# A change to a kernel

A Trainium2 kernel in raw Bass. Each change is traced through the code before it is run; then its result is given, and at the end why.

## The inputs

The reference program's inputs, by name, type and shape:

~~~text
x: float32 [4, 1024, 256]
ctx_2048: float32 [4, 64, 512]
L0_attn_w_qkva: float32 [256, 768]
L0_attn_gamma: float32 [256]
L0_xattn_Wq: float32 [256, 1024]
L0_xattn_Wkv: float32 [512, 2048]
L0_xattn_null_kv: float32 [2, 64]
L0_xattn_Wout: float32 [1024, 256]
L0_xattn_ln_scale: float32 [256]
L0_xattn_ln_bias: float32 [256]
L0_ffn_w_gate: float32 [1024, 256]
L0_ffn_w_up: float32 [1024, 256]
L0_ffn_w_down: float32 [256, 1024]
~~~

## The kernel

This version passes the check below. Parts that the changes do not touch are left out, as marked.

~~~python
from contextlib import ExitStack
import concourse.bass as bass
from concourse import mybir
F32 = mybir.dt.float32
F32R = mybir.dt.float32r
BF16 = mybir.dt.bfloat16
I16 = mybir.dt.int16
ALU = mybir.AluOpType
ACT = mybir.ActivationFunctionType
AX = mybir.AxisListType
P = 128
MAGIC = 12582912.0
QMAX = 127.0
CLIP = 1e-5
def decoder_layer(nc, x, ctx_in, w_qkva, gamma, Wq, Wkv, null_kv, Wout, ln_scale, ln_bias,
                  w_gate, w_up, w_down, out):
    B, N, D = x.shape
    MK, CTX = ctx_in.shape[1:]
    INNER = Wq.shape[1]
    DH = null_kv.shape[1]
    H = INNER // DH
    FI = w_gate.shape[0]
    T = B * N // P
    TB = N // P
    KD = D // P
    GT = 4
    GN = GT * P
    NG = T // GT
    HC = INNER // P
    J = MK + 1
    HB = H // 2
    CC = CTX // P
    FC = FI // P
    BM = B * MK
# ... lines 35 to 37 left out
    with ExitStack() as stack:
        def sbuf(name, shape, dt=F32):
            return stack.enter_context(nc.sbuf_tensor(name, shape, dt))
        def sem(name):
            return stack.enter_context(nc.semaphore(name))
        psum = stack.enter_context(nc.psum_tensor("psum", [P, 8, 512], F32))
        def bank(b, n=512):
            return psum[:, b, 0:n]
        def banks(b, n):
            return psum[:, b:b + n, :]
        xs = sbuf("xs", [P, T, D])
        VW = sbuf("VW", [P, B, HC, D])
        NR = P
# ... lines 51 to 93 left out
        with ExitStack() as early:
            region_w = early.enter_context(nc.sbuf_tensor("region_w", [P, KD * B * H * MK], F32))
            region_a = early.enter_context(nc.sbuf_tensor("region_a", [P, GT * D + 4 * KD * GN], F32))
            w1hi = early.enter_context(nc.sbuf_tensor("w1hi", [P, KD, 3 * D], F32R))
            w1lo = early.enter_context(nc.sbuf_tensor("w1lo", [P, KD, 3 * D], F32R))
            xT1hi = early.enter_context(nc.sbuf_tensor("xT1hi", [P, 2, KD, GN], F32R))
            xT1lo = early.enter_context(nc.sbuf_tensor("xT1lo", [P, 2, KD, GN], F32R))
            region_b = early.enter_context(nc.sbuf_tensor("region_b", [P, 2048 + 9216], F32))
# ... lines 102 to 107 left out
        def carve(region, spec):
            views, at = {}, 0
            for name, n in spec:
                views[name] = region[:, at:at + n]
                at += n
            assert at <= region.shape[1], (at, region.shape)
            return views
        GD = GT * D
# ... lines 116 to 129 left out
        wv = f["wv"].rearrange("p (k n) -> p k n", k=CC)
# ... lines 131 to 133 left out
        ctxThi = xT1hi_flat[:, 0:CC * BM].rearrange("p (k n) -> p k n", k=CC)
        kvwhi = xT1hi_flat[:, CC * BM:].rearrange("p (r k n) -> p r k n", r=2, k=CC)
        kvwlo = xT1lo_flat[:, 0:CC * BM].rearrange("p (r k n) -> p r k n", r=2, k=CC)
        ctxTlo = xT1lo_flat[:, CC * BM:].rearrange("p (k n) -> p k n", k=CC)
        kvT = f["kvT"].rearrange("p (r n) -> p r n", r=4)
        yTs = f["kvT"].rearrange("p (t d) -> p t d", t=GT)
        COPIED = 5
        WHOLE = 4
        def slot_of(h):
            return h - h % 4 + 2 * (h % 2) + (h % 4) // 2
        vw_flat = VW[:, :, :, :].rearrange("p b c n -> p (b c n)")
        wk = vw_flat[:, 0:CC * INNER].rearrange("p (k n) -> p k n", k=CC)
        wqT = vw_flat[:, CC * INNER:CC * INNER + HC * D].rearrange("p (c n) -> p c n", c=HC)
        xn1 = [a["xn"].rearrange("p (t d) -> p t d", t=GT),
               vw_flat[:, B * HC * D - GD:].rearrange("p (t d) -> p t d", t=GT)]
        WN = FI * D // P
# ... lines 150 to 175 left out
        wk_loaded = sem("wk_loaded")
        wv_loaded = sem("wv_loaded")
        null_loaded = sem("null_loaded")
        ln_loaded = sem("ln_loaded")
        FFN_LOADS = (16 * KD, 16 * KD, 16 * FC)
# ... lines 181 to 196 left out
        q_psum = sem("q_psum")
        sig_ready = sem("sig_ready")
        hid_done = sem("hid_done")
        y1_done = sem("y1_done")
        yT_psum = sem("yT_psum")
        yT_copied = sem("yT_copied")
        x1_done = sem("x1_done")
        st2_done = sem("st2_done")
        mv2_done = sem("mv2_done")
        ve2_done = sem("ve2_done")
        rstd2_done = sem("rstd2_done")
        nmr2_done = sem("nmr2_done")
        ctxT_psum = sem("ctxT_psum")
# ... lines 210 to 234 left out
        wscale_done = sem("wscale_done")
# ... lines 236 to 297 left out
        def positive(value):
            return not isinstance(value, int) or value > 0
        def registers(eng, *values):
            return [value if isinstance(value, int) else eng.to_reg(value) for value in values]
        def exists(n, count):
            return not isinstance(n, int) or 0 <= n < count
        def upto(n, count):
            return min(n, count) if isinstance(n, int) else n
        def filling(n):
            return isinstance(n, int) and 0 <= n < 5
        late_pairs = VW[:, :, HC // 2:, :].rearrange("p b c n -> p b (c n)")
        wsum = VW[:, B - 1, HC - 1, :]
        def e_of(t):
            return late_pairs[:, 2 * t:2 * t + 2, 0:HB * J] if t < 2 else \
                e2[:, t % 2, :].rearrange("p (r n) -> p r n", r=2)
        def p_of(t):
            return p2[:, 1 - t % 2, :]
        def score_bank(t):
            return 6 if t < 2 else 0
        def gate_bank(n):
            return 4 if n < T - 2 else 0
        def nh_of(t):
            return nh_end if t >= T - 6 and t % 2 == 0 else nh3
        def half(n):
            return n >> 1
        def batch(n):
            b = n >> (TB.bit_length() - 1)
            return b if isinstance(b, int) else b.with_bounds(min_val=0, max_val=B - 1)
        def groups(step):
            for g in range(-2, NG + 2):
                step(g, g % 2)
        def steps(step):
            for n in range(T):
                step(n, n % 4)
        block = stack.enter_context(nc.Block())
        @block.sync
        def _(sp):
            def load_by_columns(i, w):
                for k in range(w.shape[1] // P):
                    at = k * w.shape[0]
                    sp.dma_start(raw[i][:, at:at + w.shape[0]].rearrange("p (o c) -> p o c", c=P),
                                 w[:, k * P:(k + 1) * P].rearrange("(o p) c -> p o c", p=P)).then_inc(ffn_loaded[i], 16)
            def weight_T(i, wT):
                sp.wait_ge(tern_ready, i + 1)
                sp.dma_start_transpose(wT[:, :, :].rearrange("p k (o c) -> p (k o) c", c=P), tern[i]).then_inc(wT_ready[i], 16)
            sp.dma_start(xs[:, GT * 0:GT * 1, :], x_t[:, GT * 0:GT * 1, :]).then_inc(x_loaded[0], 16)
            sp.dma_start(w1, w_qkva.rearrange("(k p) n -> p k n", p=P)) \
                .then_inc(w1_loaded, 16)
            sp.dma_start(gcol[:, :], gamma.rearrange("(k p) -> p k", p=P),
                 allow_slow_non_contiguous=True) \
                .then_inc(gcol_loaded, 16)
            sp.dma_start(xs[:, GT * 1:GT * 2, :], x_t[:, GT * 1:GT * 2, :]).then_inc(x_loaded[1], 16)
            sp.dma_start(xs[:, GT * 2:GT * 3, :], x_t[:, GT * 2:GT * 3, :]).then_inc(x_loaded[2], 16)
            load_by_columns(0, w_gate)
            load_by_columns(1, w_up)
            sp.dma_start(xs[:, GT * 3:, :], x_t[:, GT * 3:, :]).then_inc(x_loaded[3], 16)
            load_by_columns(2, w_down)
            sp.dma_start(ctx_raw, ctx_in.rearrange("b m c -> (b m) c").rearrange("(r p) c -> p r c", p=P)) \
# ... lines 356 to 358 left out
            sp.dma_start(wk, Wkv[:, 0:INNER].rearrange("(k p) n -> p k n", p=P)) \
                .then_inc(wk_loaded, 16)
            for i in range(2):
                sp.dma_start(nulls[0:DH, i:i + 1], null_kv[i].rearrange("(d o) -> d o", o=1)) \
                    .then_inc(null_loaded, 16)
                sp.dma_start(nulls[DH:P, i:i + 1], null_kv[i].rearrange("(d o) -> d o", o=1)) \
                    .then_inc(null_loaded, 16)
            sp.dma_start(wv, Wkv[:, INNER:2 * INNER].rearrange("(k p) n -> p k n", p=P)) \
                .then_inc(wv_loaded, 16)
            sp.dma_start(wout, Wout.rearrange("(c p) n -> p c n", p=P)) \
                .then_inc(wout_loaded, 16)
            sp.dma_start(ls_bc[:, :], ln_scale.rearrange("(o d) -> o d", o=1).broadcast_to([P, D])) \
                .then_inc(ln_loaded, 16)
            sp.dma_start(lb_bc[:, :], ln_bias.rearrange("(o d) -> o d", o=1).broadcast_to([P, D])) \
                .then_inc(ln_loaded, 16)
            weight_T(0, wgT)
            weight_T(1, wuT)
            weight_T(2, wdT)
            def transpose_h(t):
                sp.wait_ge(nh_ready, t + 1)
                if t > 1:
                    sp.wait_ge(down_psum, t - 1)
                sp.dma_start_transpose(nhT3[t % 2], nh_of(t)).then_inc(nhT_ready[t % 2], 16)
            def transpose_z(t):
                sp.wait_ge(n3_ready, t + 1)
                if t > 1:
                    sp.wait_ge(up_psum, t - 1)
                sp.dma_start_transpose(nT3[:, t % 2, :, :], n3[:, t % 2, :]).then_inc(nT_ready[t % 2], 16)
            def store(t):
                sp.wait_ge(x3_done, t + 1)
                sp.dma_start(out_t[:, t, :], xs[:, t, :]).then_inc(stored, 16)
            def stages2_3(n, u4):
                if n == T - 1:
                    transpose_z(n - 3)
                if exists(n - 6, T):
                    transpose_h(n - 6)
                if n < T - 1 and exists(n - 3, T):
                    transpose_z(n - 3)
                if n < T - 1 and exists(n - 7, T):
                    store(n - 7)
# ... lines 399 to 414 left out
            store(T - 1)
            sp.wait_ge(stored, 16 * T)
        @block.gpsimd
        def _(pool):
# ... lines 419 to 430 left out
            def rounded(i):
                pool.wait_ge(wrecip_done, 1)
                pool.tensor_scalar(raw[i], raw[i], wrecip[:, (2, 3, 0)[i]:(2, 3, 0)[i] + 1], MAGIC, ALU.mult, ALU.add) \
                    .then_inc(magic_added, 1)
                pool.wait_ge(magic_added, i + 1)
                pool.tensor_scalar(raw[i], raw[i], 1.0, -MAGIC, ALU.mult, ALU.add).then_inc(round_done, 1)
            def split_context():
                pool.wait_ge(q_psum, NG)
                pool.wait_ge(ctxT_ready, 1)
                pool.tensor_copy(ctxThi, ctxT).then_inc(ctxT_hi_ready, 1)
                pool.wait_ge(ctxT_hi_ready, 1)
                pool.tensor_tensor(ctxTlo, ctxT, ctxThi.bitcast(F32), ALU.subtract).then_inc(ctxT_lo_ready, 1)
            def split_kvw(i):
                w = (wk if i < HC else wv)[:, :, (i % HC) * P:(i % HC + 1) * P]
                pool.wait_ge(wk_loaded if i < HC else wv_loaded, 16)
                if i > WHOLE + 1:
                    pool.wait_ge(fT_psum, i - 1)
                pool.tensor_copy(kvwhi[:, i % 2, :, :], w).then_inc(kvw_hi, 1)
                pool.wait_ge(kvw_hi, i - WHOLE + 1)
                pool.tensor_tensor(kvwlo[:, i % 2, :, :], w, kvwhi[:, i % 2, :, :].bitcast(F32), ALU.subtract) \
                    .then_inc(kvw_ready, 1)
            def stage1(g, u):
                if exists(g + 2, NG):
                    pool.wait_ge(pw_in_set, 2 * (g + 2) + 2)
                    pool.tensor_tensor(pw_out[:, :], pw_in[:, :], expo[:, :], ALU.pow).then_inc(pw_done, 1)
                if g == NG:
                    split_context()
                if exists(g - 2, NG):
                    pool.wait_ge(ve2_done, g - 1)
                    pool.tensor_tensor(rstd2[:, (g - 2) * GT:(g - 1) * GT], ve2[:, :], expo[:, 0:GT], ALU.pow) \
                        .then_inc(rstd2_done, 1)
                if exists(g - 1, COPIED):
                    pool.wait_ge(yT_copied, g)
                    rows = xs[:, (g - 1) * GT:g * GT, :]
                    pool.tensor_tensor(rows, rows, yTs, ALU.add).then_inc(x1_done, 1)
                if isinstance(g, int) and g == NG - 2:
                    pool.wait_ge(null_loaded, 64)
                    pool.tensor_scalar(nulls_neg[:, :], nulls[:, :], -1.0, 0.0, ALU.mult, ALU.add) \
                        .then_inc(nulls_negated, 1)
                    rounded(0)
                    rounded(1)
                if isinstance(g, int) and g == NG - 1:
                    rounded(2)
# ... lines 474 to 481 left out
            pool.wait_ge(wout_loaded, 16)
            pool.tensor_tensor(wsum, wout[:, 0, :], wout[:, 1, :], ALU.add).then_inc(wout_summed, 1)
            for pair in range(2, HC):
                pool.wait_ge(wout_summed, pair - 1)
                pool.tensor_tensor(wsum, wsum, wout[:, pair, :], ALU.add).then_inc(wout_summed, 1)
            split_kvw(HC + 5)
            def add_output(t):
                v = t % 2
                pool.wait_ge(y2_ready, t + 1)
                pool.tensor_tensor(y2[:, v, :], y2[:, v, :], ls_bc[:, :], ALU.mult).then_inc(y2_scaled, 1)
                pool.wait_ge(y2_scaled, t + 1)
                pool.tensor_tensor(y2[:, v, :], y2[:, v, :], lb_bc[:, :], ALU.add).then_inc(y2_biased, 1)
                pool.wait_ge(y2_biased, t + 1)
                pool.tensor_tensor(xs[:, t, :], xs[:, t, :], y2[:, v, :], ALU.add).then_inc(x2_done, 1)
            def probabilities(t):
                v = t % 2
# ... lines 498 to 500 left out
                if t < 2:
                    if t == 1:
                        pool.wait_ge(kvw_ready, 2 * HC - WHOLE)
                    for hh in range(2):
                        heads = slice(hh * HB, (hh + 1) * HB)
                        pool.tensor_tensor(p_of(t).rearrange("p (h j) -> p h j", j=MK)[:, heads, :],
                                           e_of(t)[:, hh, :].rearrange("p (h j) -> p h j", j=J)[:, :, 0:MK],
                                           rden[:, v, heads].unsqueeze(2).broadcast_to([P, HB, MK]), ALU.mult) \
                            .then_inc(*((p_ready, 1) if hh == 1 else (p_first, 1)))
                else:
                    e = e2[:, v, :].rearrange("p (h j) -> p h j", j=J)
# ... lines 512 to 514 left out
            def cast_h(t):
                pool.wait_ge(hq_done, t + 1)
                if t == T - 6:
                    pool.wait_ge(xT2_psum, T // 2)
                elif t > T - 6:
                    pool.wait_ge(nhT_ready[t % 2], 16 * (t // 2))
                elif t > 0:
                    pool.wait_ge(nhT_ready[(t - 1) % 2], 16 * ((t - 1) // 2 + 1))
                pool.tensor_copy(nh_of(t), nq3).then_inc(nh_ready, 1)
            def deviation4(t):
                u = t % 2
                pool.wait_ge(mv4_done, t + 1)
                if t > 1:
                    pool.wait_ge(z_ready, t - 1)
                pool.tensor_scalar(sc4[:, u, 0:1], mv4[:, u, 1:2], 1e-5, None, ALU.add).then_inc(ve4_done, 1)
                pool.wait_ge(ve4_done, t + 1)
                pool.tensor_tensor(sc4[:, u, 1:2], sc4[:, u, 0:1], expo[:, 0:1], ALU.pow).then_inc(rstd4_done, 1)
                pool.wait_ge(rstd4_done, t + 1)
                pool.tensor_scalar(sc4[:, u, 2:3], mv4[:, u, 0:1], sc4[:, u, 1:2], -1.0, ALU.mult, ALU.mult) \
                    .then_inc(nmr4_done, 1)
            def deviation3(t):
                u = t % 2
                pool.wait_ge(mv3_done, t + 1)
                pool.tensor_scalar(sc3[:, u, 0:1], mv3[:, u, 1:2], 1e-6, None, ALU.add).then_inc(ve3_done, 1)
                pool.wait_ge(ve3_done, t + 1)
                pool.tensor_tensor(sc3[:, u, 1:2], sc3[:, u, 0:1], expo[:, 0:1], ALU.pow).then_inc(rstd3_done, 1)
                pool.wait_ge(rstd3_done, t + 1)
                pool.tensor_scalar(sc3[:, u, 2:3], mv3[:, u, 0:1], sc3[:, u, 1:2], -1.0, ALU.mult, ALU.mult) \
                    .then_inc(nmr3_done, 1)
            def quantise_z(t):
                v = t % 2
                pool.wait_ge(qr_done, t + 1)
                pool.tensor_scalar(z3[:, v, :], z3[:, v, :], qr[:, v, 1:2], MAGIC, ALU.mult, ALU.add) \
                    .then_inc(zq_done, 1)
                pool.wait_ge(zq_done, t + 1)
                if t > 1:
                    pool.wait_ge(nT_ready[v], 16 * (t // 2))
                pool.tensor_scalar(n3[:, v, :], z3[:, v, :], 1.0, -MAGIC, ALU.mult, ALU.add).then_inc(n3_ready, 1)
            def stages2_3(n, u4):
                if exists(n - 1, T):
# ... lines 555 to 586 left out
        @block.scalar
        def _(act):
            act.preload_act_table(ACT.Sigmoid)
            def absum_of(i):
                act.wait_ge(ffn_loaded[i], FFN_LOADS[i])
                act.activation(tern[i], raw[i], ACT.Abs, accum_out=absum[:, i:i + 1]).then_inc(absum_done, 1)
            def stage1(g, u):
                v = 1 - u
                if exists(g - 1, COPIED):
                    act.wait_ge(yT_psum, g)
                    if positive(g - 1):
                        act.wait_ge(x1_done, g - 1)
                    act.activation(yTs, banks(6, 2).rearrange("p b (t d) -> p (b t) d", d=D), ACT.Copy) \
                        .then_inc(yT_copied, 1)
                if exists(g, NG):
                    act.wait_ge(a_psum, g + 1)
                    if positive(2 * g):
                        act.wait_ge(hid_done, 2 * g)
                    if positive(g - 1):
                        act.wait_ge(y1_done, g - 1)
                    act.activation(hid[:, u, :, :], banks(2, 2), ACT.Sigmoid).then_inc(sig_ready, 1)
                if exists(g + 1, NG):
                    act.wait_ge(xT1_psum, g + 2)
                    if positive(g):
                        act.wait_ge(q_psum, g)
                    act.activation(xT1hi[:, v, :, :], banks(0, 2), ACT.Copy).then_inc(xT1_hi, 1)
                if exists(g + 2, NG):
                    act.wait_ge(nmr1_done, g + 3)
                    if positive(g + 1):
                        act.wait_ge(xT1_psum, g + 1)
                    for t in range(GT):
                        act.activation(xn1[u][:, t, :], xs[:, (g + 2) * GT + t, :], ACT.Identity,
                                       bias=nmr1[:, u, t:t + 1], scale=r1[:, u, t:t + 1]).then_inc(xn1_done, 1)
                if g in (1, 2, 3):
                    absum_of(g - 1)
                if isinstance(g, int) and g == NG - 1:
                    act.wait_ge(ctxT_psum, 1)
                    act.activation(ctxT.rearrange("p k n -> p (k n)"), banks(0, 2).rearrange("p b n -> p (b n)"),
                                   ACT.Copy).then_inc(ctxT_ready, 1)
            act.wait_ge(w1_loaded, 16)
            act.wait_ge(gcol_loaded, 16)
            for k in range(KD):
                act.activation(w1hi[:, k, :], w1[:, k, :], ACT.Copy, scale=gcol[:, k:k + 1]).then_inc(w1_hi, 1)
            groups(stage1)
            act.preload_act_table(ACT.Exp)
# ... lines 632 to 635 left out
            def put_kvT(i):
                act.wait_ge(fT_psum, i + 1)
                if positive(i - 3):
                    act.wait_ge(fold_psum, i - 3 if i - 4 < HC else HC + (i - 4 - HC) // 2 + 1)
                null = 0 if i < HC else 1
                act.activation(kvT[:, i % 4, :], bank(i % 2, BM), ACT.Identity, bias=nulls_neg[:, null:null + 1]) \
                    .then_inc(kvT_ready, 1)
            def put_keys_hi(i):
                if i == 0:
                    act.wait_ge(wT_ready[0], 16)
                    act.wait_ge(wT_ready[1], 16)
                act.wait_ge(fold_psum, i + 1)
                for half_ in range(2):
                    at = slot_of(2 * i + half_) * MK
                    act.activation(Mhi[:, :, :, at:at + MK],
                                   bank(2 + 2 * (i % 2) + half_).rearrange("p (k b j) -> p k b j", k=KD, b=B),
                                   ACT.Copy).then_inc(m_hi, 1)
            def put_values_second(q):
                if q == 0:
                    act.wait_ge(wT_ready[2], 16)
                if q == 2:
                    act.wait_ge(p_ready, 2)
                act.wait_ge(fold_psum, HC + q + 1)
                for half_ in range(2):
                    act.activation(VW[:, 2:4, 2 * q + half_, :], bank(3 + 2 * half_).rearrange("p (b n) -> p b n", b=2),
                                   ACT.Copy).then_inc(vw_second, 1)
            def norm2(n, slot):
                act.activation(xn2[:, slot, :], xs[:, n, :], ACT.Identity, bias=nmr2[:, bass.ds(n, 1)],
                               scale=rstd2[:, bass.ds(n, 1)]).then_inc(xn2_ready, 1)
            def norm2_pair(q, r):
                if positive(q - 1):
                    act.wait_ge(xT2_psum, q - 1)
                norm2(2 * q, 2 * r)
                norm2(2 * q + 1, 2 * r + 1)
            def xT2_pair(q, r):
                act.wait_ge(xT2_psum, q + 1)
                if positive(4 * q - 4):
                    act.wait_ge(sim_psum, 4 * q - 4)
                act.activation(xT2hi[:, r, :, :], bank(6).rearrange("p (k n) -> p k n", k=KD), ACT.Copy) \
                    .then_inc(xT2_ready, 1)
            def norm_out(n, v):
                act.wait_ge(nmr3_done, n)
                if positive(n - 2):
                    act.wait_ge(x2_done, n - 2)
                act.activation(y2[:, v, :], bank(7, D), ACT.Identity, bias=sc3[:, v, 2:3],
                               scale=sc3[:, v, 1:2]).then_inc(y2_ready, 1)
            def silu_gate(n, v):
                if n < T - 2:
                    act.preload_act_table(ACT.Silu)
                act.wait_ge(gate_psum, n - 4)
                act.wait_ge(zw_done, n - 4)
                if positive(n - 6):
                    act.wait_ge(hq_done, n - 6)
                act.activation(hid3[v], banks(gate_bank(n), 2).rearrange("p b n -> p (b n)"), ACT.Silu,
                               scale=hzw[:, (n - 5) % 4, 2:3]).then_inc(silu_ready, 1)
            def quantise_h(t):
                if t < T - 6:
                    act.wait_ge(qr_done, t + 3)
                else:
                    act.wait_ge(qrh_done, t - (T - 6) + 1)
                if t > 0:
                    act.wait_ge(nh_ready, t)
                act.wait_ge(h_ready, t + 1)
                act.activation(nq3, hid3[t % 2], ACT.Copy, scale=qr[:, t % 2, 0:1]).then_inc(hq_done, 1)
            def norm3(n, v):
                act.wait_ge(nmr4_done, n - 2)
                if positive(n - 4):
                    act.wait_ge(n3_ready, n - 4)
                act.activation(z3[:, v, :], xs[:, n - 3, :], ACT.Identity, bias=sc4[:, v, 2:3],
                               scale=sc4[:, v, 1:2]).then_inc(z_ready, 1)
            act.wait_ge(nulls_negated, 1)
            put_kvT(0)
            for i in range(HC):
                put_kvT(i + 1)
                if i == HC - 1:
                    xT2_pair(0, 0)
                put_keys_hi(i)
                if i == 5:
                    act.wait_ge(nmr2_done, NG)
                    norm2_pair(0, 0)
            def exponential(t):
                act.wait_ge(shift_done, t + 1)
                act.wait_ge(sim_sub, 2 * t + 2)
                e = e_of(t) if t < 2 else e2[:, t % 2, :]
                act.activation(e, e, ACT.Exp, scale=-1.0).then_inc(exp_done, 1)
# ... lines 721 to 734 left out
            act.wait_ge(vnull_psum, 1)
            act.activation(vnull[:, :], psum[0:NR, 7, 0:D], ACT.Copy).then_inc(vnull_hi, 1)
            norm2(4, 0)
            put_values_second(3)
# ... lines 739 to 786 left out
            act.activation(nhT3[(T - 1) % 2][:, 0:FC // 2, :].rearrange("p k n -> p (k n)"),
                           bank(4).bitcast(BF16)[:, 0:FI // 2], ACT.Copy).then_inc(last_T, 1)
        @block.vector
        def _(dve):
            def ternary(i):
                dve.wait_ge(round_done, i + 1)
                dve.tensor_scalar(tern[i], raw[i], 1.0, -1.0, ALU.min, ALU.max).then_inc(tern_ready, 1)
            def stats2(g):
                dve.wait_ge(x1_done, g + 1)
                for t in range(GT):
                    dve.bn_stats(st2[:, t, :], xs[:, g * GT + t, :]).then_inc(st2_done, 1)
                for t in range(GT):
                    dve.wait_ge(st2_done, GT * g + t + 1)
                    dve.bn_aggr(mv2[:, t, :], st2[:, t, :]).then_inc(mv2_done, 1)
                dve.wait_ge(mv2_done, GT * (g + 1))
                dve.tensor_scalar(ve2[:, :], mv2[:, :, 1], 1e-5, None, ALU.add).then_inc(ve2_done, 1)
            def shift2(g):
                dve.wait_ge(rstd2_done, g + 1)
                dve.scalar_tensor_tensor(out=nmr2[:, g * GT:(g + 1) * GT], in0=mv2[:, :, 0], scalar=-1.0,
                                         in1=rstd2[:, g * GT:(g + 1) * GT], op0=ALU.mult, op1=ALU.mult) \
                    .then_inc(nmr2_done, 1)
            def xT1_lesser(g, slot):
                dve.wait_ge(xT1_hi, g + 1)
                dve.tensor_tensor(xT1lo[:, slot, :, :], banks(0, 2), xT1hi[:, slot, :, :].bitcast(F32),
                                  ALU.subtract).then_inc(xT1_ready, 1)
            def stage1(g, u):
                v = 1 - u
                if exists(g + 2, NG):
                    dve.wait_ge(x_loaded[min(g + 2, 3) if isinstance(g, int) else 3], 16)
                    for t in range(GT):
                        dve.bn_stats(st1[:, t, :], xs[:, (g + 2) * GT + t, :]).then_inc(st1_done, 1)
                    for t in range(GT):
                        count, = registers(dve, GT * (g + 2) + t + 1)
# ... lines 820 to 822 left out
                    dve.wait_ge(mv1_done, GT * (g + 3))
                    dve.tensor_scalar(pw_in[:, 0:GT], mv1[:, :, 1], 1e-5, None, ALU.add).then_inc(pw_in_set, 1)
                    dve.tensor_scalar(pw_in[:, GT:2 * GT], mv1[:, :, 1], 0.0, None, ALU.max) \
                        .then_inc(pw_in_set, 1)
                if isinstance(g, int) and g == -1:
                    xT1_lesser(g + 1, v)
                if exists(g - 2, NG):
                    stats2(g - 2)
                if exists(g - 1, NG) and g - 1 >= COPIED:
                    rows = xs[:, (g - 1) * GT:g * GT, :]
                    dve.wait_ge(yT_psum, g)
                    dve.tensor_tensor(rows, rows, banks(6, 2).rearrange("p b (t d) -> p (b t) d", d=D), ALU.add) \
                        .then_inc(x1_done, 1)
                if exists(g + 2, NG):
                    dve.wait_ge(pw_done, g + 3)
                    dve.scalar_tensor_tensor(out=nrm[:, 0, :], in0=pw_out[:, 0:GT], scalar=D ** 0.5,
                                             in1=pw_out[:, GT:2 * GT], op0=ALU.mult, op1=ALU.mult) \
                        .then_inc(nrm_done, 1)
                    dve.wait_ge(nrm_done, 3 * (g + 2) + 1)
# ... lines 842 to 863 left out
                if exists(g, NG):
# ... lines 865 to 868 left out
                    for k in range(KD):
                        dve.tensor_tensor_scan(out=hid[:, u, k, :], data0=hid[:, u, k, :], data1=bank(4 + k),
                                               initial=hid[:, v, k, GN - 1:GN] if u == 1 else 0.0,
                                               op0=ALU.mult, op1=ALU.add).then_inc(hid_done, 1)
                if exists(g + 1, NG) and not (isinstance(g, int) and g == -1):
                    xT1_lesser(g + 1, v)
                if exists(g, NG):
                    dve.wait_ge(q_psum, g + 1)
                    dve.wait_ge(hid_done, 2 * g + 2)
                    if positive(g - 1):
                        dve.wait_ge(yT_psum, g - 1)
                    dve.tensor_tensor(y1[:, u, :, :], banks(2, 2), hid[:, u, :, :], ALU.mult) \
                        .then_inc(y1_done, 1)
                if isinstance(g, int) and g == NG - 1:
                    ternary(1)
                if isinstance(g, int) and g == NG:
                    dve.wait_ge(wqT_psum, 2)
                    dve.tensor_scalar(wqT[:, HC // 2:HC, :].rearrange("p c n -> p (c n)"),
# ... lines 887 to 890 left out
                if g == 5:
                    dve.wait_ge(tot_psum, 1)
                    dve.tensor_scalar(wscale[:, 2:4], bank(6, 2), 1.0 / (FI * D), CLIP, ALU.mult, ALU.max) \
                        .then_inc(wscale_done, 1)
                    dve.tensor_scalar(wscale[:, 0:2], psum[:, 6, 2:3].broadcast_to([P, 2]), 1.0 / (FI * D), CLIP,
                                      ALU.mult, ALU.max).then_inc(wscale_done, 1)
                    dve.wait_ge(wscale_done, 2)
                    dve.reciprocal(wrecip[:, :], wscale[:, :]).then_inc(wrecip_done, 1)
            groups(stage1)
            def put_keys_lo(i):
                for half_ in range(2):
                    at = slot_of(2 * i + half_) * MK
                    dve.wait_ge(m_hi, 2 * i + half_ + 1)
                    dve.tensor_tensor(Mlo[:, :, :, at:at + MK],
                                      bank(2 + 2 * (i % 2) + half_).rearrange("p (k b j) -> p k b j", k=KD, b=B),
                                      Mhi[:, :, :, at:at + MK].bitcast(F32), ALU.subtract).then_inc(m_lo, 1)
            def put_values_first(q):
                if q == 0:
                    dve.wait_ge(wT_ready[2], 16)
                if q == 2:
                    dve.wait_ge(p_ready, 1)
                dve.wait_ge(fold_psum, HC + q + 1)
                for half_ in range(2):
                    dve.tensor_copy(VW[:, 0:2, 2 * q + half_, :], bank(2 + 2 * half_).rearrange("p (b n) -> p b n", b=2)) \
                        .then_inc(vw_first, 1)
            def xT2_lesser(q, r):
                dve.wait_ge(xT2_ready, q + 1)
                dve.tensor_tensor(xT2lo[:, r, :, :], bank(6).rearrange("p (k n) -> p k n", k=KD), xT2hi[:, r, :, :].bitcast(F32),
                                  ALU.subtract).then_inc(xT2_lo_ready, 1)
# ... lines 920 to 939 left out
            def exp_sum(n, slot):
                dve.wait_ge(exp_done, n + 1)
                if n < 2:
                    dve.tensor_reduce(den[:, :].rearrange("p (r h) -> p r h", r=2),
                                      e_of(n).rearrange("p r (h j) -> p r h j", j=J), AX.X, ALU.add).then_inc(den_done, 1)
                else:
                    dve.tensor_reduce(den[:, :], e2[:, slot, :].rearrange("p (h j) -> p h j", j=J), AX.X, ALU.add) \
                        .then_inc(den_done, 1)
            def exp_sum_reciprocal(n, slot):
                dve.wait_ge(den_done, n + 1)
                dve.reciprocal(rden[:, slot, :], den[:, :]).then_inc(rden_done, 1)
# ... lines 951 to 966 left out
            def hidden_layer(n, v):
                dve.wait_ge(up_psum, n - 4)
                dve.wait_ge(zw_done, n - 4)
                dve.wait_ge(silu_ready, n - 4)
                dve.scalar_tensor_tensor(out=hid3[v], in0=banks(2, 2).rearrange("p b n -> p (b n)"),
                                         scalar=hzw[:, (n - 5) % 4, 3:4], in1=hid3[v], op0=ALU.mult, op1=ALU.mult) \
                    .then_inc(h_ready, 1)
            def hidden_max(n, v):
                dve.wait_ge(h_ready, n - 4)
                dve.tensor_reduce(amax[:, v, 0:1], hid3[v], AX.X, ALU.max, apply_absolute_value=True) \
                    .then_inc(hmax_done, 1)
            def hidden_weight(t, v):
                dve.tensor_scalar(hzw[:, (t + 2) % 4, 0:1], qs[:, v, 0:1], wscale[:, 0:1], None, ALU.mult) \
                    .then_inc(hw_done, 1)
            def stats4(t):
                dve.wait_ge(x2_done, t + 1)
                if t > 1:
                    dve.wait_ge(nmr4_done, t - 1)
                dve.bn_stats(st4[:, t % 2, :], xs[:, t, :]).then_inc(st4_done, 1)
            def mean4(t):
                dve.wait_ge(st4_done, t + 1)
                dve.bn_aggr(mv4[:, t % 2, :], st4[:, t % 2, :]).then_inc(mv4_done, 1)
            def z_max(t):
                dve.wait_ge(z_ready, t + 1)
                dve.tensor_reduce(amax[:, t % 2, 1:2], z3[:, t % 2, :], AX.X, ALU.max, apply_absolute_value=True) \
                    .then_inc(zmax_done, 1)
# ... lines 993 to 1009 left out
            def scale_h(t):
                v = t % 2
                dve.wait_ge(hmax_done, t + 1)
                dve.tensor_scalar(qs[:, v, 0:1], amax[:, v, 0:1], CLIP, 1.0 / QMAX, ALU.max, ALU.mult) \
                    .then_inc(qsh_done, 1)
                dve.wait_ge(qsh_done, t - (T - 6) + 1)
                dve.reciprocal(qr[:, v, 0:1], qs[:, v, 0:1]).then_inc(qrh_done, 1)
                hidden_weight(t, v)
            def residual(n):
                if n < T - 6:
                    dve.wait_ge(zw_done, n + 3)
                else:
                    dve.wait_ge(hw_done, n - (T - 6) + 1)
                dve.wait_ge(down_psum, n + 1)
                dve.scalar_tensor_tensor(out=xs[:, n, :], in0=bank(5, D), scalar=hzw[:, (n + 2) % 4, 0:1],
                                         in1=xs[:, n, :], op0=ALU.mult, op1=ALU.add) \
                    .then_inc(x3_done, 1)
# ... lines 1027 to 1067 left out
            def last_values(t):
                hidden_layer(t + 5, t % 2)
            def last_max(t):
                hidden_max(t + 5, t % 2)
# ... lines 1072 to 1103 left out
            dve.wait_ge(qrh_done, 6)
            dve.tensor_scalar(row, row, qr[:, (T - 1) % 2, 0:1], MAGIC, ALU.mult, ALU.add).then_inc(last_scaled, 1)
            dve.wait_ge(last_scaled, 1)
            dve.wait_ge(nhT_ready[(T - 1) % 2], 16 * ((T - 1) // 2))
            dve.tensor_scalar(nh_of(T - 1), row, 1.0, -MAGIC, ALU.mult, ALU.add).then_inc(last_quantised, 1)
            residual(T - 3)
            dve.wait_ge(last_psum, 2)
# ... lines 1111 to 1116 left out
        def _(pe):
            def group(dst, terms):
                for i, (lhsT, rhs) in enumerate(terms):
                    mm = pe.matmul(dst, lhsT, rhs, start=i == 0, stop=i == len(terms) - 1)
                return mm
            pe.wait_ge(ident_set, 4)
            pe.wait_ge(consts_set, 4)
            def kv_T(i):
                if positive(i - 1):
                    pe.wait_ge(kvT_ready, i - 1)
                if i < WHOLE:
                    pe.wait_ge(ctxT_ready, 1)
                    pe.wait_ge(wk_loaded, 16)
                    group(bank(i % 2, BM), [(wk[:, k, i * P:(i + 1) * P], ctxT[:, k, :]) for k in range(CC)]) \
                        .then_inc(fT_psum, 1)
                    return
                pe.wait_ge(ctxT_lo_ready, 1)
                pe.wait_ge(kvw_hi, i - WHOLE + 1)
                for j, (w, c_) in enumerate(((kvwhi, ctxThi), (kvwhi, ctxTlo), (kvwlo, ctxThi))):
                    if j == 2:
                        pe.wait_ge(kvw_ready, i - WHOLE + 1)
                    for k in range(CC):
                        mm = pe.matmul(bank(i % 2, BM), w[:, i % 2, k, :], c_[:, k, :], start=j == 0 and k == 0,
                                       stop=j == 2 and k == CC - 1)
                mm.then_inc(fT_psum, 1)
            def stage1(g, u):
                v = 1 - u
                def project(part, k, b):
                    at = part * D + k * P
                    terms = [(w[:, kk, at:at + P], xT[:, u, kk, :])
                             for w, xT in ((w1hi, xT1hi), (w1lo, xT1hi), (w1hi, xT1lo)) for kk in range(KD)]
                    for i, (lhsT, rhs) in enumerate(terms):
                        if i == 2 * KD:
                            pe.wait_ge(xT1_ready, g + 1)
                        mm = pe.matmul(bank(b), lhsT, rhs, start=i == 0, stop=i == len(terms) - 1)
                    return mm
                if exists(g, NG):
                    pe.wait_ge(w1_split, KD)
                    pe.wait_ge(xT1_hi, g + 1)
                    if positive(2 * g):
                        pe.wait_ge(hid_done, 2 * g)
                    project(1, 0, 4)
                if g == NG:
                    kv_T(0)
                if exists(g - 1, NG):
                    pe.wait_ge(y1_done, g)
                    if positive(g - 1):
                        pe.wait_ge(yT_copied if g - 2 < COPIED else x1_done, g - 1)
                    if g == 6:
                        pe.wait_ge(wscale_done, 2)
                    for t in range(GT):
                        for k in range(KD):
                            at = (t % 2) * D + k * P
                            mm = pe.transpose(psum[:, 6 + t // 2, at:at + P], y1[:, v, k, t * P:(t + 1) * P],
                                              ident[:, :])
                    mm.then_inc(yT_psum, 1)
                if exists(g, NG):
                    if positive(g):
                        pe.wait_ge(y1_done, g)
                    project(2, 0, 2)
                    project(2, 1, 3).then_inc(a_psum, 1)
# ... lines 1178 to 1195 left out
                if exists(g, NG):
                    pe.wait_ge(sig_ready, g + 1)
                    project(0, 0, 2)
                    project(0, 1, 3).then_inc(q_psum, 1)
                if g == 5:
                    pe.wait_ge(absum_done, 3)
                    pe.wait_ge(yT_copied, 5)
                    group(bank(6, 3), [(ones[:, :], absum[:, :])]).then_inc(tot_psum, 1)
            groups(stage1)
            def wq_T(part):
                for c_ in range(part * HC // 2, (part + 1) * HC // 2):
                    for k in range(KD):
                        mm = pe.transpose(psum[:, 2 + c_ // 2, (c_ % 2) * D + k * P:(c_ % 2) * D + (k + 1) * P],
                                          wq_raw[:, k, c_ * P:(c_ + 1) * P], ident[:, :])
                mm.then_inc(wqT_psum, 1)
            def fold_keys(i):
                pe.wait_ge(wqT0_ready, 1)
                pe.wait_ge(wqT1_ready, 1)
                pe.wait_ge(kvT_ready, i + 1)
                if positive(i - 1):
                    pe.wait_ge(m_lo, 2 * (i - 1))
                first = 2 + 2 * (i % 2)
                for k in range(KD):
                    for half_ in range(2):
                        rows = slice(half_ * DH, (half_ + 1) * DH)
                        mm = pe.matmul(psum[:, first + half_, k * BM:(k + 1) * BM], wqT[rows, i, k * P:(k + 1) * P],
                                       kvT[rows, i % 4, :], start=True, stop=True)
                mm.then_inc(fold_psum, 1)
# ... lines 1224 to 1241 left out
            def null_values():
                pe.wait_ge(nv_set, 2)
                pe.wait_ge(wout_summed, HC - 1)
                pe.matmul(psum[0:NR, 7, 0:D], nvsel[:, :], wsum, start=True, stop=True).then_inc(vnull_psum, 1)
            def pair_T(q, r):
                pe.wait_ge(xn2_ready, 2 * q + 2)
                if positive(q):
                    pe.wait_ge(xT2_lo_ready, q)
                for k in range(KD):
                    for t in range(2):
                        mm = pe.transpose(psum[:, 6, k * 2 * P + t * P:k * 2 * P + (t + 1) * P],
                                          xn2[:, 2 * r + t, k * P:(k + 1) * P], ident[:, :])
                mm.then_inc(xT2_psum, 1)
            pe.wait_ge(wq_loaded, 16)
            pe.wait_ge(y1_done, NG)
            wq_T(0)
            pe.wait_ge(hid_done, 2 * NG)
            wq_T(1)
            kv_T(1)
            for i in range(HC):
                kv_T(i + 2)
                fold_keys(i)
                if i == HC - 2:
                    pe.wait_ge(x1_done, NG)
                    pair_T(0, 0)
            def scores_half(n, hh, u4, q, b):
                pe.wait_ge(xT2_lo_ready, q + 1)
                if positive(2 * n - 1 + hh):
                    pe.wait_ge(sim_sub, 2 * n - 1 + hh)
                group(bank(score_bank(n) + hh), [(xT[:, (u4 // 2) % 2, k, (u4 % 2) * P:(u4 % 2 + 1) * P],
                                  m[:, k, b, hh * HB * MK:(hh + 1) * HB * MK])
                                 for k in range(KD) for xT, m in ((xT2hi, Mhi), (xT2hi, Mlo), (xT2lo, Mhi))]) \
                    .then_inc(sim_psum, 1)
# ... lines 1275 to 1294 left out
            def down(t, n):
                pe.wait_ge(nhT_ready[t % 2], 16 * (t // 2 + 1))
                pe.wait_ge(pT1_ready, upto(n + 1, T))
                if positive(n - 4):
                    pe.wait_ge(silu_ready, min(n - 4, T - 7))
                if t > 0:
                    pe.wait_ge(x3_done, t)
                group(bank(5, D), [(nhT3[t % 2][:, k, :], wdT[:, k, :]) for k in range(FC)]).then_inc(down_psum, 1)
            def gate_up(n, slot, down_between=None):
                pe.wait_ge(nT_ready[slot], 16 * ((n - 5) // 2 + 1))
                def up():
                    if positive(n - 5):
                        pe.wait_ge(h_ready, n - 5)
                    for j in range(2):
                        mm = group(bank(2 + j), [(nT3[:, slot, k, :], wuT[:, k, j * 512:(j + 1) * 512]) for k in range(KD)])
                    mm.then_inc(up_psum, 1)
# ... lines 1311 to 1398 left out
_INS = ['x', 'ctx_2048', 'L0_attn_w_qkva', 'L0_attn_gamma', 'L0_xattn_Wq', 'L0_xattn_Wkv', 'L0_xattn_null_kv',
        'L0_xattn_Wout', 'L0_xattn_ln_scale', 'L0_xattn_ln_bias', 'L0_ffn_w_gate', 'L0_ffn_w_up', 'L0_ffn_w_down']
def kernel(**inputs):
# ... lines 1402 to 1407 left out
    for name in _INS:
        a = _np.ascontiguousarray(inputs[name])
        arrays[f"in_{name}_dram"] = a
        args.append(nc.dram_tensor(f"in_{name}_dram", a.shape, _mybir.dt.from_np(a.dtype), kind="ExternalInput").ap())
    shape = arrays["in_x_dram"].shape
    args.append(nc.dram_tensor("out_dram", shape, _mybir.dt.float32, kind="ExternalOutput").ap())
# ... lines 1414 to 1417 left out
~~~

## The check

Each version is built for the chip and then run in the instruction-level simulator with its race detector on. The run must end, and the outputs must be finite and agree with the reference within bounds. A version can fail by a data race, a semaphore race, a deadlock, NaN or inf, wrong values, a read of memory that it has not written, or a refusal by the build. The simulator fills memory that was never written with NaN and refuses most reads of bytes that still belong to an earlier tile. The race detector takes semaphore waits and drains, with what follows from them, as order. Queue order serves between TensorE's matmuls and transposes, except in the row-tile case below; on another engine it does not order a compute instruction's write after an earlier compute instruction's read, whatever the distance. It also counts as data races, when nothing orders them, two engines on one PSUM bank and 32-partition quadrant, reads included; two matmuls from different row tiles of one tiling mode into one bank and quadrant; and two Pool instructions in which different Q7 cores both read or both write the same 16 partitions, the cores being counted from each operand's start partition. A wait on an engine's compute instruction covers its earlier compute instructions. Most reads of SBUF or PSUM bytes last written under another tensor's name are refused, padding included.

## Change 1, to the kernel above

~~~diff
--- before.py
+++ after.py
@@ -137,7 +137,11 @@
         ctxTlo = xT1lo_flat[:, CC * BM:].rearrange("p (k n) -> p k n", k=CC)
         kvT = f["kvT"].rearrange("p (r n) -> p r n", r=4)
         yTs = f["kvT"].rearrange("p (t d) -> p t d", t=GT)
+        y_planes = f["wv"][:, 0:KD * GN].bitcast(I16).rearrange("p (s n) -> p s n", s=2)
+        y_planes_T = f["wv"][:, KD * GN:2 * KD * GN].bitcast(I16).rearrange("p (s j d) -> p s j d", s=2, d=P)
+        yTs_planes = f["wv"][:, 2 * KD * GN:3 * KD * GN]
         COPIED = 5
+        WHOLE_Y = 4
         WHOLE = 4
         def slot_of(h):
             return h - h % 4 + 2 * (h % 2) + (h % 4) // 2
@@ -200,6 +204,9 @@
         y1_done = sem("y1_done")
         yT_psum = sem("yT_psum")
         yT_copied = sem("yT_copied")
+        y_split = sem("y_split")
+        y_plane_T = [sem(f"y_plane_T{i}") for i in range(2)]
+        y_merged = sem("y_merged")
         x1_done = sem("x1_done")
         st2_done = sem("st2_done")
         mv2_done = sem("mv2_done")
@@ -318,6 +325,12 @@
             return 4 if n < T - 2 else 0
         def nh_of(t):
             return nh_end if t >= T - 6 and t % 2 == 0 else nh3
+        def y_plane(u, plane):
+            return a["y"][:, u * KD * GN:(u + 1) * KD * GN].bitcast(I16).rearrange("p (n s) -> p n s", s=2)[:, :, plane]
+        def merged_plane(plane):
+            return yTs_planes.bitcast(I16).rearrange("p (t k d s) -> p k t d s", t=GT, k=KD, s=2)[:, :, :, :, plane]
+        def turned_plane(plane):
+            return y_planes_T[:, plane, :, :].rearrange("p (k t) d -> p k t d", k=KD)
         def half(n):
             return n >> 1
         def batch(n):
@@ -363,17 +376,29 @@
                     .then_inc(null_loaded, 16)
                 sp.dma_start(nulls[DH:P, i:i + 1], null_kv[i].rearrange("(d o) -> d o", o=1)) \
                     .then_inc(null_loaded, 16)
-            sp.dma_start(wv, Wkv[:, INNER:2 * INNER].rearrange("(k p) n -> p k n", p=P)) \
-                .then_inc(wv_loaded, 16)
+            wv_rows = Wkv[:, INNER:2 * INNER].rearrange("(k p) n -> p k n", p=P)
+            sp.dma_start(wv[:, CC - 1:, :], wv_rows[:, CC - 1:, :]).then_inc(wv_loaded, 16)
             sp.dma_start(wout, Wout.rearrange("(c p) n -> p c n", p=P)) \
                 .then_inc(wout_loaded, 16)
             sp.dma_start(ls_bc[:, :], ln_scale.rearrange("(o d) -> o d", o=1).broadcast_to([P, D])) \
                 .then_inc(ln_loaded, 16)
             sp.dma_start(lb_bc[:, :], ln_bias.rearrange("(o d) -> o d", o=1).broadcast_to([P, D])) \
                 .then_inc(ln_loaded, 16)
+            def transpose_y(g):
+                for plane in range(2):
+                    sp.wait_ge(y_split, 2 * (g - WHOLE_Y) + plane + 1)
+                    if g > WHOLE_Y:
+                        sp.wait_ge(y_merged, 2 * (g - WHOLE_Y))
+                    sp.dma_start_transpose(y_planes_T[:, plane, :, :], y_planes[:, plane, :]) \
+                        .then_inc(y_plane_T[plane], 16)
+            for g in range(WHOLE_Y, NG - 1):
+                transpose_y(g)
             weight_T(0, wgT)
             weight_T(1, wuT)
+            transpose_y(NG - 1)
             weight_T(2, wdT)
+            sp.wait_ge(x1_done, NG)
+            sp.dma_start(wv[:, 0:CC - 1, :], wv_rows[:, 0:CC - 1, :]).then_inc(wv_loaded, 16)
             def transpose_h(t):
                 sp.wait_ge(nh_ready, t + 1)
                 if t > 1:
@@ -442,7 +467,7 @@
                 pool.tensor_tensor(ctxTlo, ctxT, ctxThi.bitcast(F32), ALU.subtract).then_inc(ctxT_lo_ready, 1)
             def split_kvw(i):
                 w = (wk if i < HC else wv)[:, :, (i % HC) * P:(i % HC + 1) * P]
-                pool.wait_ge(wk_loaded if i < HC else wv_loaded, 16)
+                pool.wait_ge(wk_loaded if i < HC else wv_loaded, 16 if i < HC else 32)
                 if i > WHOLE + 1:
                     pool.wait_ge(fT_psum, i - 1)
                 pool.tensor_copy(kvwhi[:, i % 2, :, :], w).then_inc(kvw_hi, 1)
@@ -459,10 +484,17 @@
                     pool.wait_ge(ve2_done, g - 1)
                     pool.tensor_tensor(rstd2[:, (g - 2) * GT:(g - 1) * GT], ve2[:, :], expo[:, 0:GT], ALU.pow) \
                         .then_inc(rstd2_done, 1)
-                if exists(g - 1, COPIED):
+                if exists(g - 1, WHOLE_Y):
                     pool.wait_ge(yT_copied, g)
                     rows = xs[:, (g - 1) * GT:g * GT, :]
                     pool.tensor_tensor(rows, rows, yTs, ALU.add).then_inc(x1_done, 1)
+                elif exists(g - 1, COPIED):
+                    for plane in range(2):
+                        pool.wait_ge(y_plane_T[plane], 16)
+                        pool.tensor_copy(merged_plane(plane), turned_plane(plane)).then_inc(y_merged, 1)
+                    pool.wait_ge(y_merged, 2)
+                    rows = xs[:, (g - 1) * GT:g * GT, :]
+                    pool.tensor_tensor(rows, rows, yTs_planes.rearrange("p (t d) -> p t d", t=GT), ALU.add).then_inc(x1_done, 1)
                 if isinstance(g, int) and g == NG - 2:
                     pool.wait_ge(null_loaded, 64)
                     pool.tensor_scalar(nulls_neg[:, :], nulls[:, :], -1.0, 0.0, ALU.mult, ALU.add) \
@@ -590,9 +622,21 @@
             def absum_of(i):
                 act.wait_ge(ffn_loaded[i], FFN_LOADS[i])
                 act.activation(tern[i], raw[i], ACT.Abs, accum_out=absum[:, i:i + 1]).then_inc(absum_done, 1)
+            def merge_y(g):
+                for plane in range(2):
+                    act.wait_ge(y_plane_T[plane], 16 * (g - WHOLE_Y + 1))
+                    if plane == 0:
+                        act.wait_ge(x1_done, g)
+                    act.activation(merged_plane(plane), turned_plane(plane), ACT.Copy).then_inc(y_merged, 1)
             def stage1(g, u):
                 v = 1 - u
-                if exists(g - 1, COPIED):
+                if exists(g - 1, NG) and g - 1 >= WHOLE_Y:
+                    act.wait_ge(y1_done, g)
+                    for plane in range(2):
+                        if g - 1 > WHOLE_Y:
+                            act.wait_ge(y_plane_T[plane], 16 * (g - 1 - WHOLE_Y))
+                        act.activation(y_planes[:, plane, :], y_plane(v, plane), ACT.Copy).then_inc(y_split, 1)
+                if exists(g - 1, WHOLE_Y):
                     act.wait_ge(yT_psum, g)
                     if positive(g - 1):
                         act.wait_ge(x1_done, g - 1)
@@ -619,6 +663,8 @@
                                        bias=nmr1[:, u, t:t + 1], scale=r1[:, u, t:t + 1]).then_inc(xn1_done, 1)
                 if g in (1, 2, 3):
                     absum_of(g - 1)
+                if g in (COPIED + 1, COPIED + 2):
+                    merge_y(g - 1)
                 if isinstance(g, int) and g == NG - 1:
                     act.wait_ge(ctxT_psum, 1)
                     act.activation(ctxT.rearrange("p k n -> p (k n)"), banks(0, 2).rearrange("p b n -> p (b n)"),
@@ -709,6 +755,8 @@
                 put_kvT(i + 1)
                 if i == HC - 1:
                     xT2_pair(0, 0)
+                if i == 0:
+                    merge_y(NG - 1)
                 put_keys_hi(i)
                 if i == 5:
                     act.wait_ge(nmr2_done, NG)
@@ -826,13 +874,13 @@
                         .then_inc(pw_in_set, 1)
                 if isinstance(g, int) and g == -1:
                     xT1_lesser(g + 1, v)
+                if exists(g - 2, NG) and g - 2 >= COPIED:
+                    rows = xs[:, (g - 2) * GT:(g - 1) * GT, :]
+                    dve.wait_ge(y_merged, 2 * (g - 1 - WHOLE_Y))
+                    dve.tensor_tensor(rows, rows, yTs_planes.rearrange("p (t d) -> p t d", t=GT), ALU.add) \
+                        .then_inc(x1_done, 1)
                 if exists(g - 2, NG):
                     stats2(g - 2)
-                if exists(g - 1, NG) and g - 1 >= COPIED:
-                    rows = xs[:, (g - 1) * GT:g * GT, :]
-                    dve.wait_ge(yT_psum, g)
-                    dve.tensor_tensor(rows, rows, banks(6, 2).rearrange("p b (t d) -> p (b t) d", d=D), ALU.add) \
-                        .then_inc(x1_done, 1)
                 if exists(g + 2, NG):
                     dve.wait_ge(pw_done, g + 3)
                     dve.scalar_tensor_tensor(out=nrm[:, 0, :], in0=pw_out[:, 0:GT], scalar=D ** 0.5,
@@ -875,8 +923,10 @@
                 if exists(g, NG):
                     dve.wait_ge(q_psum, g + 1)
                     dve.wait_ge(hid_done, 2 * g + 2)
-                    if positive(g - 1):
+                    if positive(g - 1) and g - 2 < WHOLE_Y:
                         dve.wait_ge(yT_psum, g - 1)
+                    elif positive(g - 1):
+                        dve.wait_ge(y_split, 2 * (g - 1 - WHOLE_Y))
                     dve.tensor_tensor(y1[:, u, :, :], banks(2, 2), hid[:, u, :, :], ALU.mult) \
                         .then_inc(y1_done, 1)
                 if isinstance(g, int) and g == NG - 1:
@@ -1158,12 +1208,10 @@
                     project(1, 0, 4)
                 if g == NG:
                     kv_T(0)
-                if exists(g - 1, NG):
+                if exists(g - 1, WHOLE_Y):
                     pe.wait_ge(y1_done, g)
                     if positive(g - 1):
-                        pe.wait_ge(yT_copied if g - 2 < COPIED else x1_done, g - 1)
-                    if g == 6:
-                        pe.wait_ge(wscale_done, 2)
+                        pe.wait_ge(yT_copied, g - 1)
                     for t in range(GT):
                         for k in range(KD):
                             at = (t % 2) * D + k * P
@@ -1199,7 +1247,7 @@
                     project(0, 1, 3).then_inc(q_psum, 1)
                 if g == 5:
                     pe.wait_ge(absum_done, 3)
-                    pe.wait_ge(yT_copied, 5)
+                    pe.wait_ge(yT_copied, WHOLE_Y)
                     group(bank(6, 3), [(ones[:, :], absum[:, :])]).then_inc(tot_psum, 1)
             groups(stage1)
             def wq_T(part):
@@ -1262,7 +1310,7 @@
                 kv_T(i + 2)
                 fold_keys(i)
                 if i == HC - 2:
-                    pe.wait_ge(x1_done, NG)
+                    pe.wait_ge(wscale_done, 2)
                     pair_T(0, 0)
             def scores_half(n, hh, u4, q, b):
                 pe.wait_ge(xT2_lo_ready, q + 1)
~~~

### Trace

1. Hunks in order.
 - Views `y_planes`, `y_planes_T`, `yTs_planes` over `f["wv"]`; `WHOLE_Y = 4`.
 - Semaphores `y_split`, `y_plane_T[2]`, `y_merged`.
 - Helpers `y_plane`, `merged_plane`, `turned_plane`.
 - SP: `wv` load split in two; `transpose_y` for groups 4..7 among the `weight_T` calls; late load after `x1_done`.
 - Pool: `wv_loaded` wait becomes 32; group 4 merges planes.
 - ACT: splits `y1`, `merge_y` at g = 6, 7 and after `put_kvT(1)`; PSUM copy only for groups 0..3.
 - DVE: residual add moves from g-1 to g-2; `y1` waits on `y_split`.
 - PE: `yT` transposes only for groups 0..3; bank 6 waits changed; `pair_T` waits `wscale_done`.

2. Sizes. `banks(0, 2)` into `[KD, GN]` gives KD = 2, D = 256, GN = 512. `xT1hi_flat` holds 2048 = CC*BM + 2*CC*P, and the key copy fills a bank with KD*BM = 512, so BM = 256 and CC = 4. With B = 4, MK = 64. `f["kvT"]` is 1024 wide, equal to GT*D. INNER = 1024 and HC = 8 fit the loops; NG = 8 is taken from their shape. `wv` is 4096 words: planes 0..1023, turned planes 1024..2047, merged 2048..3071, early chunk `wv[:, 3:, :]` at 3072..4095. These are disjoint and inside one region name. No allocation grows.

3. Does the layout restore the values? The transpose input is `[128, 1024]` of 2-byte elements, the output `[128, 8, 128]`, with j = n // 128 = k*4 + t since n = k*512 + t*128 + p. `turned_plane` splits `(k t)` accordingly. `merged_plane` writes `(t k d s)`, that is column t*256 + k*128 + d, the layout of `yTs`. Each side has three free dims with matching counts. The destination is SBUF and 128 partitions is a multiple of 16, as the Trainium skill's DMA page asks for 2-byte transposes from SP. Each int16 passes through fp32 on ACT exactly, since it is below 2^24.

4. Group 4. ACT g=5 (v=0): waits `y1_done` 5, splits slot 0, `y_split` 1, 2. SP `transpose_y(4)`: waits 1, then 2; each plane raises its own semaphore to 16. Pool g=5: waits both at 16, copies, `y_merged` 2, waits 2, adds, `x1_done` 5. ACT's earlier read of those xs rows for `xn1` reaches Pool through `y_split`, SP and the DMA count. No cycle: nothing in ACT's or DVE's stage 5 waits for `x1_done` 5.

5. Group 5. ACT g=6: `y1_done` 6, `y_plane_T` at 16 before overwriting each plane, `y_split` 4. SP waits 3 and 4, with `y_merged` 2, so turned planes are no longer being read. ACT `merge_y(5)` waits 32 and `x1_done` 5: Pool's read of the merged buffer is finished. `y_merged` 4. DVE g=7: `wait_ge(y_merged, 2*(7-1-4))` = 4, adds, `x1_done` 6, then `stats2(5)` waits 6.

6. Group 6. ACT g=7 splits slot 0 after 32; SP waits 5, 6 and `y_merged` 4; `merge_y(6)` waits 48 and `x1_done` 6, which DVE posts near the start of its stage 7. DVE reaches that through stage 6, whose `y1` waits `y_split` 2. No circle. DVE g=8 waits 6 and posts `x1_done` 7.

7. Group 7 and possible deadlock. ACT g=8 splits after 48, `y_split` 8. SP reaches `transpose_y(7)` after `weight_T(0)` and `weight_T(1)`, needing `tern_ready` 2; `ternary(1)` is in DVE stage 7 and needs Pool's `rounded(1)` at g=6, which needs `wrecip_done` from DVE stage 5. `merge_y(7)` follows `put_kvT(1)`, needing `fT_psum` 2. PE gets there by `y1_done` 8, `hid_done` 16 and `kv_T(1)`, none depending on DVE stage 9. `merge_y(7)` then waits 64 and `x1_done` 7. DVE stage 9 waits `y_merged` 8 and posts `x1_done` 8. Pool stage 9 waits `ve2_done` 8 afterwards, and PE needs Pool's key split only from `kv_T(4)`. The chain ends.

8. Can different increments meet one wait? `y_merged` comes from Pool (1, 2) then ACT (3..8); ACT's third needs `x1_done` 5, after Pool's. Two transposes on one `y_plane_T` are never in flight together, since the next is gated by a merge that waited for the previous. `x1_done` passes from Pool to DVE by `y_merged` 4, behind `x1_done` 5.

9. The late `wv` load. SP waits `x1_done` 8: DVE's merged read done, ACT's turned reads done, all `y_planes` transposes complete. Pool's `split_kvw(8)` waits 32, the full sum of both loads; the Trainium skill's DMA page says only the full count means all data landed, and 32 is the total. The load also sits behind `weight_T(2)`, needing `tern_ready` 3. Pool posts `round_done` 3 from stage 7; the call `ternary(2)` is in left-out lines. It would close a cycle only if placed behind key folding of late pairs, and that cannot be settled here.

10. Removed PE waits. `yT_psum` now stops at 4. DVE g=5 asks 4, g=6 asks `y_split` 2, g=7 asks 4: the slot rewritten is the one already split. PE g=5 totals in bank 6 wait `yT_copied` 4, the last PSUM copy. DVE reads bank 6, then `pair_T` waits `wscale_done` 2. Losing `x1_done` NG there is covered: `xn2_ready` follows ACT's `nmr2_done` NG, which follows `stats2(7)`. Bank 7 was last read by the same fourth copy. `y1_done` for stages below NG remains before `project(2, 0, 2)`, and `y1_done` NG before `wq_T(0)`.

11. `kvT` overlays `yTs`. Pool's last `yTs` read is at its g=4; ACT waits `nulls_negated`, posted in Pool's stage 6, before `put_kvT(0)`. Ordered. Late tensors over `region_a`, `Mlo` possibly, are written by DVE after `m_hi`, behind ACT's last split in the same queue.

12. Streams of transposes. All printed ones are issued by SP, a single stream, so the corruption case of two streams does not arise.

13. Weighing. Riskiest is the reuse of `wv` before its late load; `sp.wait_ge(x1_done, NG)` and the 32 wait close it. What remains is the unseen `ternary(2)` position, any unseen `yT_psum` wait above 4 and acceptance of int16 activations. The printed lines show no fault, so the forecast is a pass.

Verdict before the run: it passes the check (chance of passing: 80 in 100).

### Result

The version passed the check. It also gave the right result on a Trainium2 chip.

## Why change 1 passed

A near version failed with a semaphore race:

~~~text
SemaphoreRace: Pool (I-411) waits for semaphore $140 y_plane_T >= 16, which can be met by SP (I-82) (incremented it to 16) and also by SP (I-84) (incremented it to 32): on hardware the wait may pass after either.
~~~

From that version to this one:

~~~diff
--- before.py
+++ after.py
@@ -206,5 +206,5 @@
         yT_copied = sem("yT_copied")
         y_split = sem("y_split")
-        y_plane_T = sem("y_plane_T")
+        y_plane_T = [sem(f"y_plane_T{i}") for i in range(2)]
         y_merged = sem("y_merged")
         x1_done = sem("x1_done")
@@ -391,5 +391,5 @@
                         sp.wait_ge(y_merged, 2 * (g - WHOLE_Y))
                     sp.dma_start_transpose(y_planes_T[:, plane, :, :], y_planes[:, plane, :]) \
-                        .then_inc(y_plane_T, 16)
+                        .then_inc(y_plane_T[plane], 16)
             for g in range(WHOLE_Y, NG - 1):
                 transpose_y(g)
@@ -491,5 +491,5 @@
                 elif exists(g - 1, COPIED):
                     for plane in range(2):
-                        pool.wait_ge(y_plane_T, 16 * (plane + 1))
+                        pool.wait_ge(y_plane_T[plane], 16)
                         pool.tensor_copy(merged_plane(plane), turned_plane(plane)).then_inc(y_merged, 1)
                     pool.wait_ge(y_merged, 2)
@@ -625,5 +625,5 @@
             def merge_y(g):
                 for plane in range(2):
-                    act.wait_ge(y_plane_T, 32 * (g - WHOLE_Y) + 16 * (plane + 1))
+                    act.wait_ge(y_plane_T[plane], 16 * (g - WHOLE_Y + 1))
                     if plane == 0:
                         act.wait_ge(x1_done, g)
@@ -635,5 +635,5 @@
                     for plane in range(2):
                         if g - 1 > WHOLE_Y:
-                            act.wait_ge(y_plane_T, 32 * (g - 1 - WHOLE_Y) - 16 * (1 - plane))
+                            act.wait_ge(y_plane_T[plane], 16 * (g - 1 - WHOLE_Y))
                         act.activation(y_planes[:, plane, :], y_plane(v, plane), ACT.Copy).then_inc(y_split, 1)
                 if exists(g - 1, WHOLE_Y):
~~~

The likeliest break was the completion count of the transposes. `transpose_y` issues plane 0 and plane 1 with only `y_split` and an older `y_merged` between them, so both can be in flight.

In the near version both raised one `y_plane_T`, and Pool's first wait was `y_plane_T >= 16`. The message says it can be met by SP (I-82), to 16, and by SP (I-84), to 32. These are likely planes 0 and 1 of group 4. Pool could then copy plane 0 before it had landed.

The rule is in the message, and the Trainium skill's DMA page gives the cause: the engines finish independently, so increments of two DMAs on one semaphore mix and a threshold can pass before the first has fully landed.

Here `y_plane_T = [sem(f"y_plane_T{i}") for i in range(2)]` gives each plane its own count. Transposes of one plane in successive groups cannot overlap: `sp.wait_ge(y_merged, 2 * (g - WHOLE_Y))` holds group 5 until `y_merged` is 2, group 6 until 4 and group 7 until 6. Every merge counted there first waited for its plane's 16, 32 or 48. Thus 16, 32, 48 and 64 each have one source. The near version itself was not run on a chip.

The trace in hindsight. The forecast was right. Step 8 decided it: separate per-plane counts, with the next transpose "gated by a merge that waited for the previous". Recounted, SP's `y_merged` waits are 2, 4 and 6, and the merge waits are 16, 32, 48 and 64, as steps 4 to 7 have them, except that they do not name the 6. It did not say that the two planes of one group are in flight together, which is why one shared semaphore fails. Step 9 left the call of `ternary(2)` open, step 11 guessed at `Mlo`, and step 13 left unseen `yT_psum` waits and int16 activations open; the pass settles these for the simulator, and the right chip result shows the int16 copies work there.

To carry over. When a change issues several DMAs that can be in flight together and waits for each separately, check that every wait value can be reached only through that DMA: one semaphore per transfer in flight, and the semaphore's next transfer ordered after the consumer's wait or after the completion that the wait counts.
